# A change to a kernel

A Trainium2 kernel in raw Bass. Each change is traced through the code before it is run; then its result is given, and at the end why.

## The inputs

From the reference program:

~~~python
kernel_name = 'mk_sandwich_d1_jaxref_r8_205f3d'
~~~

The reference program's inputs, by name, type and shape:

~~~text
L0_attn_x: float32 [2, 1024, 128]
L0_attn_Wq: float32 [128, 128]
L0_attn_Wk: float32 [128, 128]
L0_attn_Wv: float32 [128, 256]
L0_attn_Wg: float32 [128, 256]
L0_attn_Wgk1: float32 [128, 16]
L0_attn_Wgk2: float32 [16, 128]
L0_attn_bgk2: float32 [128]
L0_attn_Wo: float32 [256, 128]
L0_attn_rms_w: float32 [64]
L0_ffn_wqkv: float32 [2, 128, 1536]
L0_ffn_q_scale: float32 [2, 64]
L0_ffn_k_scale: float32 [2, 64]
L0_ffn_wo: float32 [2, 512, 128]
L0_ffn_ln_g: float32 [2, 128]
L0_ffn_ln_b: float32 [2, 128]
L0_ffn_w1: float32 [2, 128, 682]
L0_ffn_b1: float32 [2, 682]
L0_ffn_w2: float32 [2, 341, 128]
L0_ffn_b2: float32 [2, 128]
~~~

## The kernel

This version passes the check below. Parts that the changes do not touch are left out, as marked.

~~~python
from contextlib import ExitStack
import concourse.bass as bass
from concourse import mybir
F32 = mybir.dt.float32
BF16 = mybir.dt.bfloat16
U32 = mybir.dt.uint32
ALU = mybir.AluOpType
ACT = mybir.ActivationFunctionType
AX = mybir.AxisListType
P = 128
EPS = 1e-5
LN2 = 0.6931471805599453
def wait(engine, semaphore, count):
    if isinstance(count, int) and count <= 0:
        return
    engine.wait_ge(semaphore, count)
def build_program(nc, x, Wq, Wk, Wv, Wg, Wgk1, Wgk2, bgk2, Wo, rms_w,
# ... lines 18 to 22 left out
    NP = TILES_PER_BATCH
# ... lines 24 to 40 left out
    with ctx:
        def sb(name, cols, dt=F32):
            return ctx.enter_context(nc.sbuf_tensor(name, [P, cols], dt))
        def sems(names):
            return {k: ctx.enter_context(nc.semaphore(k)) for k in names.split()}
# ... lines 46 to 96 left out
        probs = sb("probs", 2 * AH * P)
        gate_sig, kd_tok = probs[:, 0:VW], probs[:, VW:VW + 2 * PW]
        gk_soft, gk_min, logsig, cum = (probs[:, AH * P + i * PW:AH * P + (i + 1) * PW] for i in range(4))
        st_x = sb("st_x", 2 * B * 6)
        mv_x = sb("mv_x", 2 * B * 2)
        ln_x = sb("ln_x", 2 * B)
        rstd_x = sb("rstd_x", 2 * B)
        dlast = sb("dlast", 2 * B * 2)
        dec_q = sb("dec_q", PW)
        dec_k = sb("dec_k", PW)
        state = sb("state", 2 * 2 * B * GDV)
        u_0 = sb("u_0", B * GDV)
        u_1 = sb("u_1", B * GDV)
        o_ss = sb("o_ss", B * GH)
        o_ln = sb("o_ln", B * GH)
        o_r = sb("o_r", B * GH)
        st_y = sb("st_y", 2 * B * 6)
        mv_y = sb("mv_y", 2 * B * 2)
        ln_y = sb("ln_y", 2 * B)
        rstd_y = sb("rstd_y", 2 * B)
        yn = sb("yn", 2 * PW)
        st_f = sb("st_f", 2 * B * 6)
        mv_f = sb("mv_f", 2 * B * 2)
        ln_f = sb("ln_f", 2 * B)
        rstd_f = sb("rstd_f", 2 * B)
        h_t = sb("h_t", B * (T + 1))
        sq = sb("sq", 2 * INNER)
        ss = sb("ss", 2 * AH)
        ssc = sb("ssc", 2 * AH)
        ss_ln = sb("ss_ln", 2 * AH)
        inv = sb("inv", 2 * AH)
        rot1 = sb("rot1", 2 * INNER)
        rot2 = sb("rot2", 2 * INNER)
        qr = sb("qr", 2 * 2 * INNER)
        qk_t = sb("qk_t", 3 * 2 * INNER)
        VC = DH + 1
        v_cur = sb("v_cur", 2 * AH * VC)
        v_mix = sb("v_mix", 4 * AH * VC)
        neg_max = sb("neg_max", AH)
        probs_t = sb("probs_t", AH * P)
        row_rec = sb("row_rec", AH)
        o_n = sb("o_n", INNER)
        o_t = sb("o_t", INNER)
        hcat = sb("hcat", 4 * D)
        st_z = sb("st_z", 6)
        mv_z = sb("mv_z", 2)
        ln_z = sb("ln_z", 1)
        rstd_z = sb("rstd_z", 1)
        zn = sb("zn", 2 * P)
        st_o = sb("st_o", NT * 6)
        mv_o = sb("mv_o", NT * 2)
        ln_o = sb("ln_o", NT)
        rstd_o = sb("rstd_o", NT)
        shift_o = sb("shift_o", NT)
        ON_ACT = 6
        xo, res = x_in, stream[DEPTH - 1]
        d = sems("d_ident d_const d_masks d_x0 d_x1 d_x2 d_low d_qk d_vg d_out_w d_gcols d_rms d_qkv d_cols d_scales d_tab d_ffn d_half d_out")
        s = sems(
            "zero_state zero_scores zero_pool cast_consts col_consts w1t_done w1t_ready wgk_done wgk_ready wout_ready "
            "x_stats x_aggr x_ln x_rstd xn_ready xt_done xnt_ready vg_done proj_done v_ready "
            "gin_ready gexp_ready glog_ready gsig_ready gate_ready gk_done kabs_ready kexp_ready "
            "ksoft_ready gmin_ready logsig_ready cum_ready dlast_ready decq_ready deck_ready qg_ready kd_ready "
            "at_done half_done kdt_done atm_ready kdtok_ready kv_done u0_ready u1_ready s0_ready s1_ready intra_done go_done "
            "osq_ready oss_ready oln_ready or_ready og1_ready og2_ready ogt_done ogt_ready y_done y_stats y_aggr "
            "y_ln y_rstd yn_ready x1_ready f_stats f_aggr f_ln f_rstd xf_ready "
            "table_ready cos_ready xtr_done ht_ready qk_done rot_ready sq_ready ss_ready ssc_ready ssl_ready inv_ready "
            "add_ready qr_ready qkt_done qkt_ready v_done vcur_ready vlow_ready vup_ready sc_done max_ready sub_ready "
            "p_ready pt0_done pt1_done pt0_ready pt1_ready pv_done rec_ready on_ready ot_done ot_ready wo_done mid_ready "
            "z_stats z_aggr z_ln z_rstd half_ready zn_ready zt_done z_ready "
            "h1_done gelu_ready hid_ready h2_done ffn_ready sto_ready mvo_ready "
            "lno_ready rstdo_ready shifto_ready xo_ready xo_act_ready res_ready last_res_ready")
        def h_cols(n):
            at = (n % B) * (T + 1) + (n // B) * P
            return h_t[:, at:at + P]
        block = ctx.enter_context(nc.Block())
        def iterate(engine, step, first=-2, end=NT + 2, before={}):
            for k in range(first, end):
                if k in before:
                    before[k]()
                step(k, k % 2)
        def staged(fn, k, parity, lag, *args):
            n = k + lag
            if isinstance(n, int) and not 0 <= n < NT:
                return
            fn(n, (parity + lag) % 2, *args)
        def paired(fn, k, lag):
            if 0 <= k + lag < NP:
                fn(k + lag, (k + lag) % 2)
        def pair_of(buf, t):
            return buf[:, t * PW:(t + 1) * PW]
        HC = B * 2 * CH
        def head_at(b, h):
            return (b * 2 + h // 2) * CH
        def y_cols(t):
            return bank[7][:, HC:HC + B * D] if t == NP - 1 else bank[0][:, PW:PW + B * D]
        def both(first, lo, hi):
            return psum[:, first * 512:(first + 2) * 512].rearrange("p (i x) -> p i x", i=2)[:, :, lo:hi]
        NG, FB = NT // GROUP, GROUP * P
        LAST = NT - 1
        def block_banks(i):
            return ((1, 2), (6, 7), (4, 5), (1, 2))[i] if i < 4 else ((6, 7), (4, 5))[i % 2]
        def product_bank(g, half):
            return 7 if (g, half) == (NG - 1, 1) else 3
        def capped(count, most):
            return min(count, most) if isinstance(count, int) else count
        @block.sync
        def _(sp):
            xv = x_in[:, :].rearrange("p (n d) -> p n d", d=D)
            for b in range(B):
                sp.dma_start(xv[:, b, :], x[b, 0:P, :]).then_inc(d["d_x0"], 16)
            sp.dma_start(consts[:, 0:P], square_consts[:, 0:P]).then_inc(d["d_ident"], 16)
            sp.dma_start(wgk1_sb[:, :], Wgk1).then_inc(d["d_low"], 16)
            sp.dma_start(wgk2_sb[0:RANK, :], Wgk2).then_inc(d["d_low"], 16)
            sp.dma_start(columns[:, 0:1], bgk2.rearrange("(p a) -> p a", a=1)).then_inc(d["d_gcols"], 16)
            for b in range(B):
                sp.dma_start(xv[:, B + b, :], x[b, P:2 * P, :]).then_inc(d["d_x1"], 16)
            sp.dma_start(consts[:, P:4 * P], square_consts[:, P:4 * P]).then_inc(d["d_const"], 16)
            for b in range(B):
                sp.dma_start(xv[:, 2 * B + b:NT:B, :],
                             x[b, 2 * P:T, :].rearrange("(t p) d -> p t d", p=P)).then_inc(d["d_x2"], 16)
            sp.dma_start(wout_sb[:, :].rearrange("p (c n) -> p c n", c=2),
                         Wo.rearrange("(c p) n -> p c n", p=P)).then_inc(d["d_out_w"], 16)
            for h2 in range(P // GDV):
                sp.dma_start(columns[h2 * GDV:(h2 + 1) * GDV, 1:2],
                             rms_w.rearrange("(p a) -> p a", a=1)).then_inc(d["d_rms"], 16)
            sp.dma_start(consts[:, 4 * P:7 * P], square_consts[:, 4 * P:7 * P]).then_inc(d["d_masks"], 16)
            for l in range(DEPTH):
                for i, src in enumerate((q_scale, k_scale)):
                    sp.dma_start(scales[:, (l * 2 + i) * DH:(l * 2 + i + 1) * DH],
                                 src[l, :].partition_broadcast(P)).then_inc(d["d_scales"], 16)
            sp.dma_start(cos_base[:, :], rotary_cos).then_inc(d["d_tab"], 16)
            sp.dma_start(sin_base[:, :], rotary_sin).then_inc(d["d_tab"], 16)
            sp.dma_start(wqkv_sb[:, :].rearrange("p (l n) -> p l n", l=DEPTH),
                         wqkv.rearrange("l k n -> k l n")).then_inc(d["d_qkv"], 16)
            sp.dma_start(wo_sb[:, :].rearrange("p (l c n) -> p l c n", l=DEPTH, c=PAIRS),
                         wo.rearrange("l (c p) n -> p l c n", p=P)).then_inc(d["d_qkv"], 16)
            sp.dma_start(w1_sb[:, :].rearrange("p (l n) -> p l n", l=DEPTH),
                         w1.rearrange("l k n -> k l n")).then_inc(d["d_ffn"], 16)
            w2v = w2_sb[:, :].rearrange("p (l c n) -> p l c n", l=DEPTH, c=NJ)
            for l in range(DEPTH):
                sp.dma_start(w2v[:, l, 0:NJ - 1, :],
                             w2[l, 0:(NJ - 1) * P, :].rearrange("(c p) n -> p c n", p=P)).then_inc(d["d_ffn"], 16)
                sp.dma_start(w2v[0:ROWS[-1], l, NJ - 1, :], w2[l, (NJ - 1) * P:HID, :]).then_inc(d["d_ffn"], 16)
                sp.dma_start(w2v[ROWS[-1]:ROWS[-1] + 1, l, NJ - 1, :], b2[l:l + 1, :]).then_inc(d["d_ffn"], 16)
            with nc.allow_non_contiguous_dma(reason="per-partition columns of the small vectors"):
                sp.dma_start(columns[:, 4:4 + DEPTH], ln_g.rearrange("l p -> p l")).then_inc(d["d_cols"], 16)
                sp.dma_start(columns[:, 4 + DEPTH:4 + 2 * DEPTH],
                               ln_b.rearrange("l p -> p l")).then_inc(d["d_cols"], 16)
                for l in range(DEPTH):
                    for half in range(2):
                        at = B1_AT + (l * 2 + half) * NJ
                        sp.dma_start(columns[:, at:at + NJ - 1],
                                       b1[l, half * HID:half * HID + (NJ - 1) * P].rearrange("(j p) -> p j", p=P)
                                       ).then_inc(d["d_cols"], 16)
                        sp.dma_start(columns[0:ROWS[-1], at + NJ - 1:at + NJ],
                                       b1[l, half * HID + (NJ - 1) * P:(half + 1) * HID].rearrange("(p a) -> p a", a=1)
                                       ).then_inc(d["d_cols"], 16)
            for l in range(DEPTH):
                for n in range(NT):
                    N = NT * l + n
                    at = (n % 4) * D
                    sp.wait_ge(s["mid_ready"], N + 1)
                    wait(sp, s["zn_ready"], N - 3)
                    sp.dma_start(hcat[:, at:at + D // 2], middle[:, (n + 2) * D:(n + 2) * D + D // 2]
                                 ).then_inc(d["d_half"], 16)
                    sp.dma_start(hcat[1:P, at + D // 2:at + D], middle[0:P - 1, (n + 2) * D + D // 2:(n + 3) * D]
                                 ).then_inc(d["d_half"], 16)
                    sp.dma_start(hcat[0:1, at + D // 2:at + D], middle[P - 1:P, n * D + D // 2:(n + 1) * D]
                                 ).then_inc(d["d_half"], 16)
            ov = res[:, :].rearrange("p (n d) -> p n d", d=D)
            for g in range(NG - 1):
                sp.wait_ge(s["res_ready"], g + 1)
                for b in range(B):
                    t0 = g * GROUP // B
                    sp.dma_start(out[b, t0 * P:(t0 + GROUP // B) * P, :].rearrange("(t p) d -> p t d", p=P),
                                 ov[:, g * GROUP + b:(g + 1) * GROUP:B, :]).then_inc(d["d_out"], 16)
            for i in range(2):
                sp.wait_ge(s["last_res_ready"], i + 1)
                t0 = TILES_PER_BATCH - 2 + i
                sp.dma_start(out[:, t0 * P:(t0 + 1) * P, :].rearrange("b p d -> p b d"),
                             ov[:, t0 * B:(t0 + 1) * B, :]).then_inc(d["d_out"], 16)
            sp.wait_ge(d["d_out"], 16 * (B * (NG - 1) + 2))
        @block.gpsimd
        def _(pool):
            pool.memset(v_cur[:, :].rearrange("p (h e) -> p h e", e=VC)[:, :, DH:VC], 1.0)
            pool.memset(v_mix[:, 0:2 * AH * VC], 0.0)
            pool.memset(middle[:, 0:2 * D], 0.0)
            for slot in range(2):
                at = (slot * NJ + NJ - 1) * GROUP * P
                pool.memset(hid[:, at:at + GROUP * P], 1.0)
            for b in range(B):
                ins = pool.memset(h_t[:, b * (T + 1):b * (T + 1) + 1], 0.0)
            ins.then_inc(s["zero_pool"], 1)
            pool.wait_ge(s["zero_pool"], 1)
            TB = TILES_PER_BATCH // 4
            def table_part(l, i, base_table, table, ready):
                c = slice(i * TB * 2 * DH, (i + 1) * TB * 2 * DH)
                sc_b = scales[:, l * 2 * DH:(l + 1) * 2 * DH].unsqueeze(1).to_broadcast([P, TB, 2 * DH])
                pool.tensor_tensor(table[:, c].rearrange("p (t c) -> p t c", c=2 * DH),
                                   base_table[:, c].rearrange("p (t c) -> p t c", c=2 * DH), sc_b, ALU.mult
                                   ).then_inc(s[ready], 1)
            def cos_part(l, i):
                table_part(l, i, cos_base, cos_t, "cos_ready")
            def sin_part(l, i):
                table_part(l, i, sin_base, sin_t, "table_ready")
            def first_cos_part():
                pool.wait_ge(d["d_tab"], 2 * 16)
                pool.wait_ge(d["d_scales"], 2 * DEPTH * 16)
                cos_part(0, 0)
            def decay_log(t, par):
                wait(pool, s["gmin_ready"], t + 1)
                wait(pool, s["ksoft_ready"], t + 1)
                wait(pool, s["cum_ready"], t)
                pool.tensor_tensor(logsig[:, :], gk_min[:, :], gk_soft[:, :], ALU.subtract
                                   ).then_inc(s["logsig_ready"], 1)
            def normalise_x(t, par):
                wait(pool, s["x_rstd"], t + 1)
                wait(pool, s["xt_done"], t - 1)
                for b in range(B):
                    at = par * B + b
                    ins = pool.tensor_scalar(xn[:, at * P:(at + 1) * P], tile_of(x_in, t * B + b),
                                             mv_x[:, 2 * at:2 * at + 1], rstd_x[:, at:at + 1], ALU.subtract, ALU.mult)
                ins.then_inc(s["xn_ready"], 1)
            def decayed(o, u, par, c):
                pool.tensor_tensor(o.rearrange("p (b v) -> p b v", b=B), u[:, :].rearrange("p (b v) -> p b v", b=B),
                                   dlast[:, par * 2 * B + c:(par + 1) * 2 * B:2].unsqueeze(2).to_broadcast([P, B, GDV]),
# ... lines 323 to 368 left out
            for l in range(DEPTH):
# ... lines 370 to 411 left out
                def rstd_of_z(n):
# ... lines 413 to 429 left out
                for n in (NT - 2, NT - 1):
                    rstd_of_z(n)
# ... lines 432 to 438 left out
        def _(pe):
# ... lines 440 to 442 left out
            def combine_gate_weights():
                pe.wait_ge(d["d_ident"], 16)
                pe.wait_ge(d["d_low"], 2 * 16)
# ... lines 446 to 464 left out
            def project_qk(t, par):
# ... lines 466 to 469 left out
                if t == 0:
                    pe.wait_ge(d["d_qk"], 2 * 16)
                mm(b_qk[:, PW:2 * PW], wqk_sb[:, P:2 * P], a)
                mm(b_qk[:, 0:PW], wqk_sb[:, 0:P], a).then_inc(s["proj_done"], 1)
            def project_vg(t, par):
# ... lines 475 to 477 left out
                if t == 0:
                    pe.wait_ge(d["d_vg"], 2 * 16)
# ... lines 480 to 620 left out
            for l in range(DEPTH):
# ... lines 622 to 698 left out
                    ins.then_inc(s["sc_done"], 1)
                def transpose_probs(n, par):
                    N = base + n
                    for a in range(2):
                        wait(pe, s["p_ready"], 2 * N + a + 1)
                        for c in range(PAIRS):
                            at = (par * AH + a * PAIRS + c) * P
                            ins = pe.transpose(p_sc[:, a * 512 + c * P:a * 512 + (c + 1) * P], probs[:, at:at + P], ident)
                        ins.then_inc(s[("pt0_done", "pt1_done")[a]], 1)
                def weigh_values(n, par):
                    N = base + n
                    wait(pe, s["qkt_ready"], capped(N + 2, base + NT))
                    wait(pe, s["vcur_ready"], N + 1)
                    wait(pe, s["vlow_ready"], N + 1)
                    wait(pe, s["vup_ready"], base + max(n - 1, 0))
                    for a in range(2):
                        wait(pe, s[("pt0_ready", "pt1_ready")[a]], N + 1)
                        for c in range(PAIRS):
                            for w in range(2):
                                v = ((n % 4) if w == 0 else par) * AH + 2 * c + a
                                at = (a * PAIRS + c) * P + w * W
                                ins = mm(p_turn[w * W:(w + 1) * W, a * 512 + c * VC:a * 512 + (c + 1) * VC],
                                         probs_t[:, at:at + W], (v_mix, v_cur)[w][:, v * VC:(v + 1) * VC])
                    ins.then_inc(s["pv_done"], 1)
                def transpose_o(n, par):
                    N = base + n
                    wait(pe, s["on_ready"], N + 1)
                    wait(pe, s["vcur_ready"], capped(N + 2, base + NT))
                    wait(pe, s["ot_ready"], N)
                    for c in range(PAIRS):
                        ins = pe.transpose(p_vo[:, c * P:(c + 1) * P], o_n[:, c * P:(c + 1) * P], ident)
                    ins.then_inc(s["ot_done"], 1)
                def project_o(n, par):
                    N = base + n
                    wait(pe, s["ot_ready"], N + 1)
                    wait(pe, s["ht_ready"], capped(N + 5, base + NT))
                    wait(pe, s["z_ready"], N - 2 if n < NT - 1 else N - 1)
                    wait(pe, s["mid_ready"], N)
                    for c in range(PAIRS):
                        ins = mm(p_mix[:, P:2 * P], o_t[:, c * P:(c + 1) * P], wo_sb[:, (l * PAIRS + c) * D:(l * PAIRS + c + 1) * D],
                                 start=(c == 0), stop=(c == PAIRS - 1))
                    ins.then_inc(s["wo_done"], 1)
                def transpose_z(n, par):
                    N = base + n
                    wait(pe, s["zn_ready"], N + 1)
                    wait(pe, s["mid_ready"], base + min(n + 3 if n < NT - 3 else n + 2, NT))
                    wait(pe, s["ht_ready"], capped(N + 7, base + NT))
                    wait(pe, s["z_ready"], N)
                    pe.transpose(p_mix[:, 3 * P:4 * P], zn[:, par * P:(par + 1) * P], ident).then_inc(s["zt_done"], 1)
                def attn_step(k, par, scored=True):
                    if scored:
                        staged(scores, k, par, 0)
                    staged(transpose_in, k, par, 3)
# ... lines 752 to 762 stand in the diff
                        transpose_z(last - 2, (last - 2) % 2)
                        if l == 0:
                            pe.wait_ge(d["d_ffn"], 16 * 7)
                        pe.wait_ge(s["rot_ready"], base + NT)
                        pe.wait_ge(s["sq_ready"], base + NT)
                    def second_block():
                        transpose_o(last, last % 2)
                        pe.wait_ge(s["pt0_ready"], base + NT)
                        pe.wait_ge(s["pt1_ready"], base + NT)
                    def third_block():
                        project_o(last, last % 2)
                        pe.wait_ge(s["on_ready"], base + NT)
                    feed_forward(l, (0, 1), {(0, 0): (first_block,), (0, 1): (second_block,), (0, 2): (third_block,),
                                             (1, 0): (lambda: transpose_z(last - 1, (last - 1) % 2),),
                                             (1, 2): (lambda: transpose_z(last, last % 2),)})
                def enter():
                    if l == 0:
                        pe.wait_ge(s["zero_pool"], 1)
                        pe.wait_ge(d["d_qkv"], 32)
                        pe.wait_ge(s["yn_ready"], NP - 1)
                    transpose_in(0, 0)
                def enter_on():
                    project_qk(0, 0)
                    transpose_in(1, 1)
                if l:
                    feed_forward(l - 1, range(2, NG), {(NG - 2, 1): (enter,), (NG - 2, 2): (enter_on,)})
                    project_qk(1, 1)
                    hidden_products(l - 1, NG - 1, 0)
                    transpose_qk(0, 0)
                    hidden_products(l - 1, NG - 1, 1)
                    transpose_in(2, 0)
                else:
                    enter()
                    enter_on()
                    gla_transpose_o(NP - 1, (NP - 1) % 2)
                    gla_project_out(NP - 1, (NP - 1) % 2)
                if l:
                    scores(0, 0)
                    project_v(0, 0)
                    iterate(pe, lambda k, par: attn_step(k, par, k > 0), first=0, end=NT)
                else:
                    iterate(pe, attn_step, first=-1, end=NT)
                drain()
            feed_forward(DEPTH - 1, range(2, NG), {})
            last_products(DEPTH - 1)
        @block.scalar
        def _(act):
            act.dma_start(wqk_sb[:, 0:P], Wq).then_inc(d["d_qk"], 16)
            act.dma_start(wqk_sb[:, P:2 * P], Wk).then_inc(d["d_qk"], 16)
            act.dma_start(wvg_sb[:, 0:GV], Wv).then_inc(d["d_vg"], 16)
            act.dma_start(wvg_sb[:, GV:2 * GV], Wg).then_inc(d["d_vg"], 16)
            act.preload_act_table_set("natural_log_exp_and_others")
            b_xg, b_qk, b_vg = bank[0][:, 0:PW], bank[1], psum[:, 1024:2048]
            def scale_out_weights():
                act.wait_ge(d["d_out_w"], 16)
                act.wait_ge(d["d_rms"], 2 * 16)
# ... lines 819 to 852 left out
            def decay_abs(t, par):
                if t == 0:
                    act.wait_ge(d["d_gcols"], 16)
# ... lines 856 to 957 left out
            act.wait_ge(d["d_cols"], 10 * 16)
            for l in range(DEPTH):
# ... lines 960 to 983 left out
                    act.activation(inv[:, :], ss_ln[:, :], ACT.Exp, scale=-0.5, bias=norm_bias_col
                                   ).then_inc(s["inv_ready"], 1)
                def copy_qk_t(n, par):
                    N = base + n
                    wait(act, s["qkt_done"], N + 1)
                    wait(act, s["sc_done"], N)
                    at = n % 3 * 2 * INNER
                    act.activation(qk_t[:, at:at + 2 * INNER], p_turn[:, :], ACT.Copy).then_inc(s["qkt_ready"], 1)
                def exponentials(n, par, a):
                    N = base + n
                    wait(act, s["sub_ready"], 2 * N + a + 1)
                    p = probs[:, par * AH * P + a * 512:par * AH * P + (a + 1) * 512]
                    act.activation(p, p, ACT.Exp).then_inc(s["p_ready"], 1)
                def copy_probs_t(n, par):
                    N = base + n
                    wait(act, s["pv_done"], N)
                    for a in range(2):
                        wait(act, s[("pt0_done", "pt1_done")[a]], N + 1)
                        act.activation(probs_t[:, a * 512:(a + 1) * 512], p_sc[:, a * 512:(a + 1) * 512], ACT.Copy
                                       ).then_inc(s[("pt0_ready", "pt1_ready")[a]], 1)
                def copy_o_t(n, par):
                    N = base + n
                    wait(act, s["ot_done"], N + 1)
                    wait(act, s["wo_done"], N)
                    act.activation(o_t[:, :], p_vo[:, :], ACT.Copy).then_inc(s["ot_ready"], 1)
                def copy_v_cur(n, par):
                    N = base + n
                    wait(act, s["v_done"], N + 1)
                    wait(act, s["pv_done"], N - 1)
                    wait(act, s["vlow_ready"], N - 1)
                    wait(act, s["vup_ready"], N - 1)
                    o = v_cur[:, par * AH * VC:(par + 1) * AH * VC].rearrange("p (h e) -> p h e", e=VC)
                    act.activation(o[:, :, 0:DH], p_vo[:, :].rearrange("p (h e) -> p h e", e=DH), ACT.Copy
                                   ).then_inc(s["vcur_ready"], 1)
                def ln_of_z(n, par):
                    N = base + n
                    wait(act, s["z_aggr"], N + 1)
                    act.activation(ln_z[:, :], mv_z[:, 1:2], ACT.Ln, bias=eps_col).then_inc(s["z_ln"], 1)
                def rstd_of_z(n, par):
                    N = base + n
                    wait(act, s["z_ln"], N + 1)
                    wait(act, s["zn_ready"], N)
                    act.activation(rstd_z[:, :], ln_z[:, :], ACT.Exp, scale=-0.5).then_inc(s["z_rstd"], 1)
                def copy_z_t(n, par):
                    N = base + n
                    wait(act, s["zt_done"], N + 1)
                    act.activation(z_t[:, bass.ds(n * P, P)], p_mix[:, 3 * P:4 * P], ACT.Identity,
                                   bias=lnb_col[l], scale=lng_col[l]).then_inc(s["z_ready"], 1)
                def attn_step(k, par):
                    staged(ln_of_squares, k, par, 1)
                    staged(inverse_norms, k, par, 1)
                    staged(copy_o_t, k, par, -1)
                    if k + 3 > 1:
# ... lines 1037 to 1048 stand in the diff
                    copy_z_t(last - 2, (last - 2) % 2)
                    act.preload_act_table_set("gelu_and_others")
                    feed_forward(l, (0, 1), {(0, 1): (lambda: copy_o_t(last, last % 2),),
                                             (1, 0): (lambda: copy_z_t(last - 1, (last - 1) % 2),),
                                             (1, 2): (lambda: copy_z_t(last, last % 2),)})
                if l:
                    feed_forward(l - 1, range(2, NG), {(NG - 2, 1): (lambda: copy_h_t(0, 0),), (NG - 1, 0): (lambda: copy_h_t(1, 1),),
                                                       (NG - 1, 2): (lambda: squares(0, 0),)})
                    act.preload_act_table_set("natural_log_exp_and_others")
                    ln_of_squares(0, 0)
                    inverse_norms(0, 0)
                    squares(1, 1)
                    copy_qk_t(0, 0)
                    copy_h_t(2, 0)
                    ln_of_squares(1, 1)
                    inverse_norms(1, 1)
                    copy_v_cur(0, 0)
                    copy_h_t(3, 1)
                    exponentials(0, 0, 0)
                    exponentials(0, 0, 1)
                    copy_qk_t(1, 1)
                    copy_probs_t(0, 0)
                    squares(2, 0)
                    copy_v_cur(1, 1)
                else:
                    last = NP - 1
                    for stage, n in ((copy_h_t, 0), (gla_o_t, last), (ln_of_f, last - 1), (rstd_of_f, last - 1),
                                     (copy_h_t, 1), (squares, 0), (ln_of_y, last),
                                     (rstd_of_y, last), (ln_of_f, last), (rstd_of_f, last)):
                        stage(n, n % 2)
                iterate(act, attn_step, first=1 if l else -1, end=NT)
                drain()
            feed_forward(DEPTH - 1, range(2, NG), {})
            act.preload_act_table_set("natural_log_exp_and_others")
            bounds = [0] + list(range(NT - GROUP, NT + 1, 2))
            for i, (n0, n1) in enumerate(zip(bounds, bounds[1:])):
                act.wait_ge(s["mvo_ready"], n1)
                act.activation(ln_o[:, n0:n1], mv_o[:, 2 * n0 + 1:2 * n1:2], ACT.Ln, bias=eps_col
                               ).then_inc(s["lno_ready"], 1)
                act.wait_ge(s["lno_ready"], i + 1)
                act.activation(rstd_o[:, n0:n1], ln_o[:, n0:n1], ACT.Exp, scale=-0.5).then_inc(s["rstdo_ready"], 1)
                if i == 0:
                    act.wait_ge(s["shifto_ready"], 1)
                    for n in range(ON_ACT, NT - GROUP):
                        act.activation(tile_of(xo, n), tile_of(stream[DEPTH], n), ACT.Identity,
                                       bias=shift_o[:, n:n + 1], scale=rstd_o[:, n:n + 1]
                                       ).then_inc(s["xo_act_ready"], 1)
        @block.vector
        def _(dve):
            dve.memset(eps_col, EPS).then_inc(s["col_consts"], 1)
            dve.memset(norm_bias_col, 15 * LN2).then_inc(s["col_consts"], 1)
            dve.memset(half_power, -0.5).then_inc(s["half_ready"], 1)
            dve.memset(state[:, 0:B * GDV], 0.0).then_inc(s["zero_state"], 1)
# ... lines 1102 to 1113 left out
            def stats_x(t, par):
                if t < 3:
                    dve.wait_ge(d[("d_x0", "d_x1", "d_x2")[t]], 16 * B)
# ... lines 1117 to 1122 left out
            def decay_min(t, par):
                if t == 0:
                    dve.wait_ge(d["d_gcols"], 16)
# ... lines 1126 to 1130 left out
            def decay_cumulate(t, par):
                if t == 0:
                    dve.wait_ge(d["d_const"], 16)
# ... lines 1134 to 1235 left out
            def cast_consts():
                dve.wait_ge(d["d_ident"], 16)
                dve.wait_ge(d["d_masks"], 16)
# ... lines 1239 to 1289 left out
            dve.wait_ge(d["d_cols"], 10 * 16)
            dve.wait_ge(s["zero_pool"], 1)
            for l in range(DEPTH):
                base = NT * l
                def rotate(n, par):
# ... lines 1295 to 1298 left out
                    wait(dve, s["add_ready"], N)
                    x = p_qk[:, :].rearrange("p (i h e) -> p i h e", i=2, e=DH)
                    for table, o in ((cos_t, rot1), (sin_t, rot2)):
                        tab = table[:, (n // B) * 2 * DH:(n // B + 1) * 2 * DH].rearrange("p (i e) -> p i e", i=2)
                        ins = dve.tensor_tensor(o[:, :].rearrange("p (i h e) -> p i h e", i=2, e=DH), x,
                                                tab.unsqueeze(2).to_broadcast([P, 2, AH, DH]), ALU.mult)
                    ins.then_inc(s["rot_ready"], 1)
                def sum_squares(n, par):
                    N = base + n
                    wait(dve, s["sq_ready"], N + 1)
                    wait(dve, s["ssc_ready"], N)
                    dve.tensor_reduce(ss[:, :], sq[:, :].rearrange("p (h e) -> p h e", e=DH), AX.X, ALU.add
                                      ).then_inc(s["ss_ready"], 1)
                def bound_squares(n, par):
                    N = base + n
                    wait(dve, s["ss_ready"], N + 1)
                    wait(dve, s["ssl_ready"], N)
                    dve.tensor_scalar(ssc[:, :], ss[:, :], 1e-24, None, ALU.max).then_inc(s["ssc_ready"], 1)
                def heads_of(buf, a, at=0):
                    return buf[:, at + a * 512:at + (a + 1) * 512].rearrange("p (c k) -> p c k", k=P)
                def row_max(n, par, a):
                    N = base + n
                    wait(dve, s["sc_done"], N + 1)
                    wait(dve, s["sub_ready"], 2 * (N - 1) + a + 1)
                    dve.tensor_reduce(neg_max[:, a * PAIRS:(a + 1) * PAIRS], heads_of(p_sc, a), AX.X, ALU.max, negate=True
                                      ).then_inc(s["max_ready"], 1)
                def subtract_max(n, par, a):
                    N = base + n
                    wait(dve, s["max_ready"], 2 * N + a + 1)
                    wait(dve, s["pt1_done"], N - 1)
                    dve.tensor_tensor(heads_of(probs, a, par * AH * P), heads_of(p_sc, a),
                                      neg_max[:, a * PAIRS:(a + 1) * PAIRS].unsqueeze(2).to_broadcast([P, PAIRS, P]), ALU.add
                                      ).then_inc(s["sub_ready"], 1)
                def weighed(at, cols):
                    t = p_turn[:, :].rearrange("p (a x) -> p a x", a=2)[:, :, 0:PAIRS * VC]
                    return t.rearrange("p a (c e) -> p a c e", e=VC)[:, :, :, at:at + cols]
                def row_reciprocals(n, par):
                    N = base + n
                    wait(dve, s["pv_done"], N + 1)
                    wait(dve, s["on_ready"], N)
                    dve.reciprocal(row_rec[:, :].rearrange("p (a c e) -> p a c e", a=2, e=1), weighed(DH, 1)
                                   ).then_inc(s["rec_ready"], 1)
                def normalise_o(n, par):
                    N = base + n
                    wait(dve, s["rec_ready"], N + 1)
                    wait(dve, s["ot_done"], N)
                    dve.tensor_tensor(o_n[:, :].rearrange("p (c a e) -> p a c e", a=2, e=DH), weighed(0, DH),
                                      row_rec[:, :].rearrange("p (a c) -> p a c", a=2).unsqueeze(3)
                                      .to_broadcast([P, 2, PAIRS, DH]), ALU.mult).then_inc(s["on_ready"], 1)
                def add_attention(n, par):
                    N = base + n
                    wait(dve, s["wo_done"], N + 1)
                    dve.tensor_tensor(middle[:, bass.ds((n + 2) * D, D)], p_mix[:, P:2 * P], tile_of(stream[l], n),
                                      ALU.add).then_inc(s["mid_ready"], 1)
                def stats_z(n, par):
                    N = base + n
                    wait(dve, d["d_half"], 48 * (N + 1))
                    wait(dve, s["z_aggr"], N)
                    dve.bn_stats(st_z[:, :], hcat[:, n % 4 * P:(n % 4 + 1) * P]).then_inc(s["z_stats"], 1)
                def aggregate_z(n, par):
                    N = base + n
                    wait(dve, s["z_stats"], N + 1)
                    wait(dve, s["zn_ready"], N)
                    dve.bn_aggr(mv_z[:, :], st_z[:, :]).then_inc(s["z_aggr"], 1)
                def normalise_z(n, par):
                    N = base + n
                    wait(dve, s["z_rstd"], N + 1)
                    wait(dve, s["zt_done"], N - 1)
# ... lines 1367 to 1384 stand in the diff
                    wait(dve, s["z_aggr"], N + 1)
                    wait(dve, s["z_rstd"], N)
                    dve.tensor_scalar(ln_z[:, :], mv_z[:, 1:2], EPS, None, ALU.add).then_inc(s["z_ln"], 1)
                def normalised(n):
                    for stage in (stats_z, aggregate_z, variance_z, normalise_z):
                        stage(n, n % 2)
# ... lines 1391 to 1398 stand in the diff
                    feed_forward(l - 1, range(2, NG), {(NG - 1, 0): (lambda: rotate(0, 0),),
                                                       (NG - 1, 2): (lambda: sum_squares(0, 0), lambda: bound_squares(0, 0))})
                    rotate(1, 1)
                    add_ffn(l - 1, NG - 1, 0)
                    add_ffn(l - 1, NG - 1, 1)
                    sum_squares(1, 1)
                    bound_squares(1, 1)
                else:
                    last = NP - 1
                    for stage, n in ((rotate, 0), (stats_y, last), (aggregate_y, last), (normalise_y, last),
                                     (sum_squares, 0), (bound_squares, 0), (stats_f, last), (aggregate_f, last)):
                        stage(n, n % 2)
                iterate(dve, attn_step, first=0 if l else -1, end=NT)
                drain()
            feed_forward(DEPTH - 1, range(2, NG), {})
            out_of_first_groups()
            add_ffn(DEPTH - 1, NG - 1, 0)
            add_ffn(DEPTH - 1, NG - 1, 1)
            for n in range(NT - GROUP, NT, 2):
                normalise_out(n)
                dve.wait_ge(s["xo_ready"], (ON_ACT + n - (NT - GROUP)) // 2 + 1)
                c = slice(n * D, (n + 2) * D)
                dve.tensor_tensor(res[:, c], xo[:, c], x_attn[:, c], ALU.add).then_inc(s["last_res_ready"], 1)
def square_constants():
    import numpy as np
    i = np.arange(128)
    ident = (i[:, None] == i[None, :])
    q = i[:, None] % 64
    k = i[None, :] % 64
    second = i[None, :] >= 64
    low = np.float32(-1e30)
    mask_b = np.where(np.where(second, k <= q, k >= q), np.float32(0), low)
    mask_a = np.where(np.where(second, k >= q, k <= q), np.float32(0), low)
    mask_a0 = np.where(~second & (k <= q), np.float32(0), low)
    causal = i[:, None] % 64 <= i[None, :] % 64
    keep = np.broadcast_to(i[None, :] % 64 != 0, (128, 128))
    return np.concatenate([np.asarray(a, np.float32) for a in
                           (ident, causal, keep, keep, mask_a, mask_b, mask_a0)], axis=1)
def rotary_tables(n, dh, window, qk_scale):
    import numpy as np
    half = np.arange(0, dh, 2, dtype=np.float32)
    freq = (np.float32(1.0) / np.power(np.float32(10000.0), half / np.float32(dh))).astype(np.float32)
    t = np.arange(n, dtype=np.float32)
    f = (t[:, None] * freq[None, :]).astype(np.float32).astype(np.float64)
    f = np.concatenate([f, f], axis=-1)
    base = ((half + np.float32(0.4 * dh)) / np.float32(1.4 * dh)).astype(np.float64)
    power = (t - n // 2).astype(np.float64) / (window // 2)
    sc = base[None, :] ** power[:, None]
    sc = np.concatenate([sc, sc], axis=-1)
    sign = np.where(np.arange(dh) < dh // 2, 1.0, -1.0)
    tabs = []
    for g in (np.cos(f), np.sin(f) * sign):
        both = np.stack([g * sc * qk_scale, g / sc], axis=1)
# ... lines 1452 to 1472 left out
~~~

## The check

Each version is built for the chip and then run in the instruction-level simulator with its race detector on. The run must end, and the outputs must be finite and agree with the reference within bounds. A version can fail by a data race, a semaphore race, a deadlock, NaN or inf, wrong values, a read of memory that it has not written, or a refusal by the build. The simulator fills memory that was never written with NaN and refuses most reads of bytes that still belong to an earlier tile. The race detector takes semaphore waits and drains, with what follows from them, as order. Queue order serves between TensorE's matmuls and transposes, except in the row-tile case below; on another engine it does not order a compute instruction's write after an earlier compute instruction's read, whatever the distance. It also counts as data races, when nothing orders them, two engines on one PSUM bank and 32-partition quadrant, reads included; two matmuls from different row tiles of one tiling mode into one bank and quadrant; and two Pool instructions in which different Q7 cores both read or both write the same 16 partitions, the cores being counted from each operand's start partition. A wait on an engine's compute instruction covers its earlier compute instructions. Most reads of SBUF or PSUM bytes last written under another tensor's name are refused, padding included.

## Change 1, to the kernel above

~~~diff
--- before.py
+++ after.py
@@ -752,11 +752,11 @@
                     staged(transpose_o, k, par, -1)
                     staged(project_qk, k, par, 2)
                     staged(transpose_qk, k, par, 1)
+                    staged(transpose_probs, k, par, 0)
                     staged(project_o, k, par, -1)
-                    staged(transpose_probs, k, par, 0)
                     staged(project_v, k, par, 1)
+                    staged(weigh_values, k, par, 0)
                     staged(transpose_z, k, par, -3)
-                    staged(weigh_values, k, par, 0)
                 def drain():
                     last = NT - 1
                     def first_block():
@@ -1037,12 +1037,12 @@
                         staged(copy_h_t, k, par, 3)
                     staged(exponentials, k, par, 0, 0)
                     staged(exponentials, k, par, 0, 1)
-                    staged(ln_of_z, k, par, -2)
-                    staged(rstd_of_z, k, par, -2)
                     staged(copy_qk_t, k, par, 1)
                     staged(copy_probs_t, k, par, 0)
                     staged(squares, k, par, 2)
                     staged(copy_v_cur, k, par, 1)
+                    staged(ln_of_z, k, par, -2)
+                    staged(rstd_of_z, k, par, -2)
                     staged(copy_z_t, k, par, -3)
                 def drain():
                     last = NT - 1
@@ -1367,18 +1367,18 @@
                     dve.tensor_scalar(zn[:, par * P:(par + 1) * P], hcat[:, n % 4 * P:(n % 4 + 1) * P], mv_z[:, 0:1],
                                       rstd_z[:, :], ALU.subtract, ALU.mult).then_inc(s["zn_ready"], 1)
                 def attn_step(k, par):
-                    staged(row_reciprocals, k, par, -1)
                     staged(normalise_o, k, par, -1)
                     staged(row_max, k, par, 0, 0)
+                    staged(row_max, k, par, 0, 1)
                     staged(subtract_max, k, par, 0, 0)
-                    staged(row_max, k, par, 0, 1)
                     staged(subtract_max, k, par, 0, 1)
+                    staged(rotate, k, par, 2)
+                    staged(add_attention, k, par, -1)
+                    staged(normalise_z, k, par, -3)
                     staged(stats_z, k, par, -2)
                     staged(aggregate_z, k, par, -2)
-                    staged(rotate, k, par, 2)
-                    staged(normalise_z, k, par, -2)
-                    staged(add_attention, k, par, -1)
                     staged(sum_squares, k, par, 2)
+                    staged(row_reciprocals, k, par, 0)
                     staged(bound_squares, k, par, 2)
                 def variance_z(n, par):
                     N = base + n
@@ -1391,8 +1391,8 @@
                 def drain():
                     last = NT - 1
                     def last_outputs():
-                        row_reciprocals(last, last % 2)
                         normalise_o(last, last % 2)
+                        normalise_z(last - 2, (last - 2) % 2)
                     feed_forward(l, (0, 1), {(0, 0): (last_outputs,), (0, 1): (lambda: normalised(last - 1),),
                                              (0, 2): (lambda: add_attention(last, last % 2),), (1, 1): (lambda: normalised(last),)})
                 if l:
~~~

### Trace

1. Hunks.
- PE `attn_step`: `transpose_probs(k)` moves before `project_o(k-1)`, and `weigh_values(k)` before `transpose_z(k-3)`. Touches `p_sc`, `p_mix`, `p_turn`.
- ACT `attn_step`: `ln_of_z` and `rstd_of_z` (k-2) move after `copy_v_cur(k+1)`. Touches `ln_z`, `rstd_z`, `z_aggr`, `z_rstd`, `zn_ready`.
- DVE `attn_step`: new order `normalise_o(k-1)`, both `row_max`, both `subtract_max`, `rotate(k+2)`, `add_attention(k-1)`, `normalise_z(k-3)` (was k-2), `stats_z(k-2)`, `aggregate_z(k-2)`, `sum_squares`, `row_reciprocals(k)` (was k-1), `bound_squares`.
- DVE `drain`: `row_reciprocals(last)` is removed, `normalise_z(last - 2)` is added after `normalise_o(last)`.

2. Counts. `row_reciprocals` at lag 0 runs for n = 0..NT-1 in the loop, so the drain removal matches. `normalise_z` at lag -3 covers 0..NT-4, the drain adds NT-3 = last-2, and `normalised` adds NT-2 and NT-1. Every tile runs once, in order.

3. Steady-state cycles, step k = 5. DVE `add_attention(4)` waits `wo_done` 5 from `project_o(4)`, which now sits behind `transpose_probs(5)`. That needs `p_ready` 12, from exponentials fed by `subtract_max(5)`, earlier on DVE. No cycle there. PE `transpose_z(2)` waits `zn_ready` 3 from `normalise_z(2)` in DVE step 5, and `mid_ready` 5 from `add_attention(4)` just before it. `normalise_z(2)` waits `z_rstd` 3 (ACT step 4) and `zt_done` 1 (PE step 3). Both are in the past.

4. `stats_z(3)` waits `d_half` 192. The SP DMA for tile 3 needs `mid_ready` 4 and `zn_ready` 0; for tile N generally `zn_ready` N-3, given by `normalise_z(N-4)` in step N-1. ACT `ln_of_z(3)` waits `z_aggr` 4 from DVE step 5, which precedes `row_reciprocals(5)`. `weigh_values(5)` needs `qkt_ready` 7 and `pt*_ready` 6, both issued on ACT before `ln_of_z(3)`. `rstd_of_z(3)` waits `zn_ready` 3, met in DVE step 5. All of these resolve.

5. Single buffers `mv_z`, `rstd_z`. `aggregate_z(3)` has `wait(dve, s["zn_ready"], N)`, covering the `normalise_z(2)` read of `mv_z`. The ACT read by `ln_of_z(2)` precedes `z_rstd` 3, which `normalise_z(2)` awaited. `rstd_z` overwrite waits `zn_ready` N. `row_rec` overwrite waits `on_ready` N. `p_turn` is rewritten by `transpose_qk`, whose waits are left out; the `on_ready` producer keeps its position.

6. `d_half` sharing: can DMA N+1 issue before the wait for 48(N+1) passes? DMA for tile N+1 waits `mid_ready` N+2, from `add_attention(N+1)` in DVE step N+2. Before, `stats_z(N)` preceded `add_attention(N+1)` in step N+2, so the DMA issue followed the wait. Now `add_attention(k-1)` comes before `stats_z(k-2)`. With k = 2, l = 0: `add_attention(1)` raises `mid_ready` to 2. SP issues tile 0's three DMAs after `mid_ready` 1, then tile 1's after `mid_ready` 2; its `zn_ready` wait of -2 is skipped. SP never waits on `d_half`. Only afterwards does `stats_z(0)` execute `wait(dve, d["d_half"], 48 * (N + 1))` = 48.

7. Six DMAs can therefore be in flight on `d_half`, totalling 96, with the wait at 48. The Trainium skill, "DMA: Bandwidth & Descriptors", states that completion is not FIFO per issuing engine, and that with two DMAs on one semaphore the later one's increments can fill the count before the earlier has landed. It also states that the sequencer writes 16 − k at once: the 127-partition and 1-partition copies use k = 1, so tile 1 contributes 30 on issue. The wait at 48 can be met by different increments, with `hcat` slot 0 incomplete.

8. Does any other line order tile 1's DMAs after tile 0's completion? `mid_ready` 2 follows `wo_done` 2, from `project_o(1)`, whose `z_ready` wait is N-2 = -1, skipped. Nothing upstream of it has awaited `d_half`, since `stats_z(0)` is the only waiter and comes later. For middle tiles SP's `zn_ready` N-3 covers only tile N-4. The gap stays open at every step.

9. PSUM bank `p_mix`. `project_o(n)` waits `z_ready` N-2, i.e. `copy_z_t(n-3)`, issued in step n, and `mid_ready` N. `transpose_z(n)` waits `mid_ready` n+3, `ht_ready` N+7 and `z_ready` N. `add_attention(k-1)` against `copy_z_t(k-3)`: the copy follows `zt_done`, which follows `mid_ready` k. These explicit waits hold in the new order. The waits of `transpose_in` are left out.

10. Drain. `normalise_z(last-2)` needs `z_rstd` NT-2, from ACT's final step, and `transpose_z(last-3)` is served in DVE step NT-1. PE's `transpose_z(last - 2)` in `first_block` now waits on DVE `last_outputs`, whose `normalise_o(last)` needs only `rec_ready` NT and `ot_done` NT-1, both from the loop. The hook placement inside `feed_forward` is left out.

11. Weighing. The `d_half` ambiguity is structural and appears at layer 0, step 2, well before any drain. The read of `hcat` depends on that same wait, so the semaphore fault comes ahead of any data race. The forecast is a semaphore race on `d_half` at `stats_z(0)`.

Verdict before the run: it fails with a semaphore race (chance of passing: 6 in 100).

### Result

The version failed with a semaphore race.

~~~text
SemaphoreRace: SP (I-97) increments semaphore 117:d_half from 48 to 64 and is not ordered after DVE (I-7678)'s wait for it >= 48, which can be met by SP (I-93) (incremented it to 16), SP (I-94) (incremented it to 32), SP (I-95) (incremented it to 48) and also by SP (I-94) (incremented it to 32), SP (I-95) (incremented it to 48) and this update: on hardware the wait may pass after either.
~~~

## Trying a fix

Step 6 found it: SP I-93 to I-95 are tile 0's copies, making 48, and I-97, from 48 to 64, belongs to tile 1. The repair tried here puts `stats_z(k-2)`'s wait before `add_attention(k-1)` releases that tile; mid-loop steps share the slip, the drain does not.

~~~diff
--- before.py
+++ after.py
@@ -1374,8 +1374,8 @@
                     staged(subtract_max, k, par, 0, 1)
                     staged(rotate, k, par, 2)
-                    staged(add_attention, k, par, -1)
                     staged(normalise_z, k, par, -3)
                     staged(stats_z, k, par, -2)
                     staged(aggregate_z, k, par, -2)
+                    staged(add_attention, k, par, -1)
                     staged(sum_squares, k, par, 2)
                     staged(row_reciprocals, k, par, 0)
~~~

`mid_ready` for tile k-1 now follows the `d_half` wait for tile k-2, so later copies cannot meet it. That wait needs only `mid_ready` from the preceding step, and `transpose_z(k-3)` still gets its count in step k, so no printed cycle appears. The drain already waits before `add_attention(last)`. The remaining risk is the left-out `feed_forward`: `normalise_z(last - 2)` in its hook could deadlock if DVE first waits for a gelu result. Chance of passing: 83 in 100.

The patched version passed the check.

The run confirms the order for this check and meets no deadlock in `feed_forward`, whose hook order was a guess from left-out lines; the patched version was not run on a chip. The patch cures the fault and gives up the early `add_attention` and the overlap of two tiles' copies. "needs only `mid_ready`" is false: SP also waits `zn_ready` N-3, from step N-1 for tile N, so no cycle arises.

## Why change 1 failed

For a wait for at least a count, an increment it did not count is safe when ordered after the wait, or after the increments it counted; that is the checker's rule. Before the change, `stats_z(k-2)` stood before `add_attention(k-1)` on DVE and gave the first of these.

A chip could be harmed too: the Trainium skill, "DMA: Bandwidth & Descriptors", reports stale partitions measured on trn2 from such sharing, so `bn_stats` could read an incomplete `hcat` slot (not run).

The trace in hindsight. Step 6 decided it; step 8 correctly excluded other orderings.

Step 7 has one false claim: the "1-partition copies use k = 1, so tile 1 contributes 30 on issue". The DMA page of the Trainium skill gives k = 1 for 127 partitions or a `[1, 1]` scalar. The single-row copy is `D // 2` long, and the page takes k from the slowest dim that is not of size 1, which gives 16 for a row of 64 elements (`hcat` is written in slots of `D` and read in slots of `P`, so `D` is 128). The supported figure is 15, from the 127-partition copy. The finding stands without it.

Steps 5, 9 and 10 rested on left-out lines: the waits of `transpose_qk` and `transpose_in`, and the hooks of `feed_forward`. The patched version moves only `add_attention` in the loop and leaves the drain as the change made it, and it passes, which settles those doubts for the checker only.

To carry over. When stages are reordered on an engine that both waits on a shared DMA semaphore and raises the semaphore releasing the next DMAs, check that the wait for batch N still precedes the release of batch N+1, or that batch N+1 is issued only after all of batch N's counted increments. If neither holds, restore one of these orders or give the batches in flight together separate semaphores.
